# A change to a kernel

A Trainium2 kernel in raw Bass. Each change is traced through the code before it is run; then its result is given, and at the end why.

## The inputs

From the reference program:

~~~python
kernel_name = 'mk_flamingo_gated_d2_seqx_r4_9e2513'
~~~

The reference program's inputs, by name, type and shape:

~~~text
x: float32 [8, 256, 256]
ctx_1024: float32 [8, 120, 256]
mask_SxS2_fk0: float32 [256, 120]
g_xattn: float32 [2]
g_ffn: float32 [2]
L0_xattn_Wq: float32 [256, 256]
L0_xattn_Wkv: float32 [512, 256]
L0_xattn_Wout: float32 [256, 256]
L0_ffn_W_fc: float32 [1024, 256]
L0_ffn_b_fc: float32 [1024]
L0_ffn_A_fc: float32 [16, 256]
L0_ffn_B_fc: float32 [1024, 16]
L0_ffn_W_proj: float32 [256, 1024]
L0_ffn_b_proj: float32 [256]
L0_ffn_A_proj: float32 [16, 1024]
L0_ffn_B_proj: float32 [256, 16]
L1_xattn_Wq: float32 [256, 256]
L1_xattn_Wkv: float32 [256, 512]
L1_ffn_gate_query: float32 [16, 256]
L1_ffn_log_temp: float32 []
L1_ffn_w1: float32 [16, 256, 1024]
L1_ffn_b1: float32 [16, 1024]
L1_ffn_w2: float32 [16, 1024, 256]
L1_ffn_b2: float32 [16, 256]
~~~

## The kernel

This version passes the check below. Parts that the changes do not touch are left out, as marked.

~~~python
from contextlib import ExitStack
import concourse.bass as bass
from concourse import mybir
F32 = mybir.dt.float32
BF16 = mybir.dt.bfloat16
I32 = mybir.dt.int32
ALU = mybir.AluOpType
ACT = mybir.ActivationFunctionType
AX = mybir.AxisListType
P = 128
EPS = 1e-5
ROUND = 12582912.0
class Sig:
    def __init__(self, sem, per=0):
        self.sem, self.per, self.n = sem, per, 0
    def up(self, ins):
        self.n += 1
        ins.then_inc(self.sem, 1)
    def wait(self, eng, b, k):
        eng.wait_ge(self.sem, b * self.per + k)
def build(nc, x, ctx_1024, mask, g_xattn, g_ffn, wq0, wkv0, wout0, w_fc, b_fc, a_fc, bb_fc, w_proj, b_proj,
          a_proj, bb_proj, wq1, wkv1, gate_query, log_temp, w1, b1, w2, b2, out):
    B, S, D = x.shape
    C = ctx_1024.shape[1]
    H, A = 16, D // 16
    FF = w_fc.shape[0]
    E, _, DFF = w1.shape
    R = a_fc.shape[0]
    CAP = 64
    NT, KT, FT = S // P, D // P, FF // P
    T = B * NT
    EF = DFF // P
    ISQ = 1.0 / 16.0
    SINK = 6
    assert B * E == P and D == 256 and FF == DFF == 1024
    with ExitStack() as cx:
        def sb(name, shape, dt=F32):
            return cx.enter_context(nc.sbuf_tensor(name, shape, dt))
        def sem(name):
            return cx.enter_context(nc.semaphore(name))
        ident = sb("ident", [P, P])
        blk8 = sb("blk8", [P, B])
        blk = sb("blk", [P, P])
        iota_c = sb("iota_c", [P, CAP])
        iota_i = sb("iota_i", [P, CAP], I32)
        identb = sb("identb", [P, P], BF16)
        posB = sb("posB", [P, NT, B, E])
        affp = sb("affp", [P, NT, 3, B, E], BF16)
        G = sb("G", [P, 2, NT * B, CAP], BF16)
# ... lines 50 to 63 left out
        ARENA = 41984
        arena = sb("arena", [P, ARENA])
        at = [0]
        def carve(shape, dt=F32):
            n = 1
            for s in shape:
                n *= s
            words = n if dt != BF16 else (n + 1) // 2
            v = arena[:, at[0]:at[0] + words]
            at[0] += words
            assert at[0] <= ARENA, at[0]
            if dt != F32:
                v = v.bitcast(dt)
            names = "abcdef"[:len(shape)]
            if len(shape) == 1:
                return v
            return v.rearrange(f"p ({' '.join(names)}) -> p {' '.join(names)}",
                               **{c: s for c, s in zip(names, shape)})
# ... lines 82 to 84 left out
        wfn = carve([FT, D])
        wpn_at = at[0]
        wpn = carve([KT, FF])
        wq1s = carve([KT, D])
# ... lines 89 to 111 left out
        wsc = carve([4, 2])
        dense_end = at[0]
        LNS = ("attn0", "ffn0", "attn1", "ffn1")
        def norm_buffers():
            return carve([NT, D]), carve([KT, S]), carve([NT, 6]), carve([NT, 2]), carve([NT]), carve([NT])
# ... lines 117 to 122 left out
        PT = carve([2, 4, P])
# ... lines 124 to 128 left out
        ri1 = carve([NT])
        here, at[0] = at[0], wpn_at
        buf_b = norm_buffers()
        qTb = carve([KT, S])
        assert at[0] <= wpn_at + KT * FF
        at[0] = 0
        E1 = carve([NT, C])
        PT1 = carve([NT, P])
        assert at[0] <= B * D
        at[0] = here
        assert at[0] <= ARENA, at[0]
        ps = cx.enter_context(nc.psum_tensor("ps", [P, 8, 512], F32))
        def bank(n, words=512):
            return ps[:, n, 0:words]
        ld_misc, ld_w, ld_ffn, ld_x = sem("ld_misc"), sem("ld_w"), sem("ld_ffn"), sem("ld_x")
        const_ready = sem("const_ready")
        consts_made = sem("consts_made")
        absmax_ready, allmax_ready, quant_step = sem("absmax_ready"), sem("allmax_ready"), sem("quant_step")
        prep_mm, prep_ev = sem("prep_mm"), sem("prep_ev")
        gate_act = sem("gate_act")
        def sig(name, per):
            return Sig(sem(name), per)
        ln_dve = [sig(f"ln_dve_{n}", 7) for n in LNS]
        rstd_ready = [sig(f"rstd_{n}", 1) for n in LNS]
        xT_mm = [sig(f"xT_mm_{n}", 1) for n in LNS]
        xT_ready = [sig(f"xT_ready_{n}", 1) for n in LNS]
        kbd_ready = sig("kbd_ready", 2)
        q_mm, q_ready = sig("q_mm", 1), sig("q_ready", 1)
        s_mm, s_masked, s_max, s_sub, s_exp = (sig(n, 8) for n in ("s_mm", "s_masked", "s_max", "s_sub", "s_exp"))
        pT_mm, pT_ready, av_mm = sig("pT_mm", 8), sig("pT_ready", 8), sig("av_mm", 8)
        att_ready = sig("att_ready", 4)
        attT_mm, attT_ready, wo_mm, x_attn0 = sig("attT_mm", 1), sig("attT_ready", 1), sig("wo_mm", 1), sig("x_attn0", 1)
        h_mm, h_ready, f_mm, x_ffn0 = sig("h_mm", 4), sig("h_ready", 8), sig("f_mm", 1), sig("x_ffn0", 2)
        q1_mm, q1_ready, s1_mm, m1_ready, e1_ready = (sig(n, p) for n, p in (
            ("q1_mm", 1), ("q1_ready", 1), ("s1_mm", 1), ("m1_ready", 2), ("e1_ready", 2)))
        p1T_mm, p1T_ready, av1_mm, r1_ready, x_attn1 = (sig(n, p) for n, p in (
            ("p1T_mm", 1), ("p1T_ready", 1), ("av1_mm", 1), ("r1_ready", 2), ("x_attn1", 2)))
        xh_ready, xl_ready, g_mm, t_ready = (sig(n, 1) for n in ("xh_ready", "xl_ready", "g_mm", "t_ready"))
        N_MISC, N_W, N_FFN, N_X = 8, 6, 6, 4
        CONSTS = 12
        EV_K0 = 13
        route_dve, route_act, route_pe = Sig(sem("route_dve")), sem("route_act"), sem("route_pe")
        ROUTED = 53
        stored = sem("stored")
        ld_w1, ld_w2, ld_b2 = sig("ld_w1", 16), sig("ld_w2", 16), sig("ld_b2", 16)
        w1h_ready, w1l_ready, w2h_ready, w2l_ready = (sig(n, 2) for n in ("w1h_ready", "w1l_ready", "w2h_ready", "w2l_ready"))
        g_ready, g_mm2, xgh_ready, xgl_ready, gt_ready = (sig(n, p) for n, p in (
            ("g_ready", 1), ("g_mm2", 5), ("xgh_ready", 2), ("xgl_ready", 2), ("gt_ready", 2)))
        m1_mm, gelu_ready, hh_ready, hl_ready = (sig(n, EF) for n in ("m1_mm", "gelu_ready", "hh_ready", "hl_ready"))
        m2_mm, y_t, yh_ready, yl_ready = sig("m2_mm", 2), sig("y_t", 2), sig("yh_ready", 2), sig("yl_ready", 2)
        yg_ready = sig("yg_ready", 8)
        gs_ready, gst_mm = (sig(n, NT) for n in ("gs_ready", "gst_mm"))
        gt2_act, gt2_dve = (sig(n, 1) for n in ("gt2_act", "gt2_dve"))
        c_mm, out_ready = sig("c_mm", 1), sig("out_ready", 1)
        def psb(n):
            return ps[:, n, :].bitcast(BF16)
        at[0] = 0
        YH, YL = [carve([E // 2, B, D], BF16) for _ in range(2)]
        w1h_at = at[0]
        w1h, w1l = [carve([2, KT, DFF], BF16) for _ in range(2)]
        w2h, w2l = [carve([2, EF, D], BF16) for _ in range(2)]
        xgh, xgl = [carve([2, KT, B * CAP], BF16) for _ in range(2)]
        hh, hl = [carve([EF, B * CAP], BF16) for _ in range(2)]
        hf = carve([3, B * CAP])
        yt = carve([2, 2, D])
        yg = carve([2, 4, D])
        experts_end = at[0]
        at[0] = w1h_at
        GT = carve([2, NT, E // 2, P], BF16)
        Gs = carve([2, NT, E, CAP], BF16)
        assert at[0] <= w1h_at + 8192
        at[0] = 0
        ls = carve([NT * B])
        mxe = carve([NT * B])
        tn = carve([NT, B * E])
        ex = carve([NT, B * E])
        KA = carve([S])
        KB = carve([NT, P])
        lnU = carve([S])
        t6 = carve([S])
        aff = carve([S])
        wk = carve([S])
        posn = carve([S])
        blkB = carve([P])
        assert at[0] <= w1h_at and experts_end <= ARENA - 4096 - 512, (at[0], experts_end)
        w1r, w2r, b2b = (arena[:, ARENA - o:ARENA - o + w] for o, w in ((4608, 2048), (2560, 2048), (512, 512)))
        w1r = w1r.rearrange("p (k f) -> p k f", k=KT)
        w2r = w2r.rearrange("p (f d) -> p f d", f=EF)
        b2b = b2b.rearrange("p (a d) -> p a d", a=2)
        block = cx.enter_context(nc.Block())
        @block.sync
        def _(sp):
            def ld(dst, src, s):
                sp.dma_start(dst, src).then_inc(s, 16)
            xv = x.rearrange("b (n p) d -> p (b n) d", p=P)
            ld(ctxn[0:C], ctx_1024.rearrange("b c d -> c b d"), ld_w)
            ld(wnat[:, 0:2], wq0.rearrange("(j p) d -> p j d", p=P), ld_w)
            ld(wnat[:, 2:6], wkv0.rearrange("(j p) d -> p j d", p=P), ld_w)
            ld(wnat[:, 6:8], wout0.rearrange("(j p) d -> p j d", p=P), ld_w)
            ld(wq1s, wq1.rearrange("(k p) n -> p k n", p=P), ld_w)
            ld(wkv1s, wkv1.rearrange("(k p) n -> p k n", p=P), ld_w)
            ld(wfn, w_fc.rearrange("(j p) d -> p j d", p=P), ld_ffn)
            ld(wpn, w_proj.rearrange("(j p) d -> p j d", p=P), ld_ffn)
            ld(bfn, bb_fc.rearrange("(j p) r -> p j r", p=P), ld_ffn)
            ld(bpn, bb_proj.rearrange("(j p) r -> p j r", p=P), ld_ffn)
            ld(afc[0:R], a_fc, ld_ffn)
            ld(apj[0:R], a_proj, ld_ffn)
            for q in range(4):
                ld(xs[:, 4 * q:4 * q + 4, :], xv[:, 4 * q:4 * q + 4, :], ld_x)
            ld(maskr, mask.rearrange("(n p) c -> p n c", p=P), ld_misc)
            ld(gqn[0:E], gate_query, ld_misc)
            ld(b8n[0:FT], b_fc.rearrange("(j p) -> j p", p=P), ld_misc)
            ld(b1n[0:E], b1, ld_misc)
            ld(bpb, b_proj.rearrange("(a d) -> a d", a=1).broadcast_to([P, D]), ld_misc)
            ld(ltb, log_temp.rearrange("(a d) -> a d", a=1).broadcast_to([P, 1]), ld_misc)
            ld(gates4[:, 0:2], g_xattn.rearrange("(a d) -> a d", a=1).broadcast_to([P, 2]), ld_misc)
            ld(gates4[:, 2:4], g_ffn.rearrange("(a d) -> a d", a=1).broadcast_to([P, 2]), ld_misc)
        def run(eng, iteration, prologue=None):
            iteration(eng, 0, first=True, rest=False, ahead=True)
            with eng.Fori(1, B - 1) as i:
                iteration(eng, i, first=True, rest=True, ahead=True)
            iteration(eng, B - 1, first=True, rest=True, ahead=False)
            iteration(eng, B, first=False, rest=True, ahead=False)
        def pool_rstd(pool, L, b):
            _, _, _, _, vpe, y0 = buf_a if L == 0 else buf_b
            ln_dve[L].wait(pool, b, 5)
            rstd_ready[L].up(pool.tensor_tensor(y0, vpe, mhalf[:, :], ALU.pow))
        def pool_keys(pool, b):
            for m in range(KT):
                kb = k0T[:, m, bass.ds(b * C, C)] if not isinstance(b, int) else k0T[:, m, b * C:b * C + C]
                kbd_ready.up(pool.tensor_tensor(kbd[:, m], kb.unsqueeze(1).broadcast_to([P, 8, C]),
                                                blk8[:, :].unsqueeze(2).broadcast_to([P, 8, C]), ALU.mult))
        def pool_iteration(pool, i, first, rest, ahead):
            def sub(s):
                if first:
                    s_max.wait(pool, i, s + 1)
                    s_sub.up(pool.tensor_tensor(Tb[:, s % 2], Tb[:, s % 2],
                                                mx[:, s % 2].unsqueeze(2).broadcast_to([P, 4, C]), ALU.subtract))
            if rest:
                pool_rstd(pool, 1, i - 1)
            for s in range(6):
                sub(s)
            if rest:
                pool_rstd(pool, 2, i - 1)
            sub(6)
            sub(7)
            if ahead:
                pool_rstd(pool, 0, i + 1)
                pool_keys(pool, i + 1)
            if rest:
                pool_rstd(pool, 3, i - 1)
                ln_dve[3].wait(pool, i - 1, 7)
                xh_ready.up(pool.tensor_copy(tiles(xh, i - 1), buf_b[0]))
        def tiles(t, b):
            return t[:, bass.ds(b * NT, NT), :] if not isinstance(b, int) else t[:, b * NT:b * NT + NT, :]
        @block.gpsimd
        def _(pool):
            pool.memset(ident[:, :], 0.0).then_inc(consts_made, 1)
            pool.memset(blk8[:, :], 1.0).then_inc(consts_made, 1)
            pool.memset(blk[:, :], 1.0).then_inc(consts_made, 1)
            pool.iota(iota_i[:, :], [[1, CAP]], base=0, channel_multiplier=0).then_inc(consts_made, 1)
            pool.memset(mhalf[:, :], -0.5).then_inc(consts_made, 1)
            pool.wait_ge(consts_made, 5)
            pool.affine_select(out=ident[:, :], in_=ident[:, :], compare_op=ALU.not_equal, fill=1.0,
                               base=0, pattern=[[-1, P]], channel_multiplier=1).then_inc(consts_made, 1)
            pool.affine_select(out=blk8[:, :], in_=blk8[:, :], compare_op=ALU.is_ge, fill=0.0,
                               base=0, pattern=[[-E, B]], channel_multiplier=1).then_inc(consts_made, 1)
            pool.affine_select(out=blk[:, :], in_=blk[:, :], compare_op=ALU.is_ge, fill=0.0,
                               base=0, pattern=[[-E, B], [0, E]], channel_multiplier=1).then_inc(consts_made, 1)
            pool.tensor_copy(iota_c[:, :], iota_i[:, :]).then_inc(consts_made, 1)
            pool.wait_ge(consts_made, 6)
            pool.tensor_copy(identb[:, :], ident[:, :]).then_inc(consts_made, 1)
            pool.wait_ge(consts_made, 10)
            pool.affine_select(out=blk8[:, :], in_=blk8[:, :], compare_op=ALU.is_ge, fill=0.0,
                               base=E - 1, pattern=[[E, B]], channel_multiplier=-1).then_inc(consts_made, 1)
            pool.affine_select(out=blk[:, :], in_=blk[:, :], compare_op=ALU.is_ge, fill=0.0,
                               base=E - 1, pattern=[[E, B], [0, E]], channel_multiplier=-1).then_inc(consts_made, 1)
            pool.wait_ge(consts_made, CONSTS)
            pool.wait_ge(absmax_ready, 2)
            pool.partition_all_reduce(wsc[:, 0], wmx[:, :], P, bass.bass_isa.ReduceOp.max).then_inc(allmax_ready, 1)
            pool.wait_ge(prep_ev, EV_K0)
            pool_rstd(pool, 0, 0)
            pool_keys(pool, 0)
            run(pool, pool_iteration)
        def transpose(pe, dst, src, parts=P):
            return pe.transpose(dst, src, ident[0:parts, 0:parts])
        def pe_transposed(pe, L, b):
            xn = (buf_a if L == 0 else buf_b)[0]
            ln_dve[L].wait(pe, b, 7)
            for k in range(KT):
                for n in range(NT):
                    last = transpose(pe, bank(0 if L == 0 else 5)[:, k * S + n * P:k * S + n * P + P],
                                     xn[:, n, k * P:k * P + P])
            xT_mm[L].up(last)
        def project(pe, to, w, wcol, xT):
            for m in range(KT):
                for k in range(KT):
                    last = pe.matmul(bank(to)[:, m * S:m * S + S], w[:, k, wcol + m * P:wcol + m * P + P], xT[:, k, :],
                                     start=(k == 0), stop=(k == KT - 1))
            return last
        def col(t, k, b):
            return t[:, k, bass.ds(b * C, C)] if not isinstance(b, int) else t[:, k, b * C:b * C + C]
        def at_batch(t, b):
            return t[:, bass.ds(b, 1)] if not isinstance(b, int) else t[:, b:b + 1]
        def pe_queries(pe, b):
            xT_ready[0].wait(pe, b, 1)
            q_mm.up(project(pe, 0, w0T, 0, buf_a[1]))
        def pe_iteration(pe, i, first, rest, ahead):
            b, p = i, i - 1
            xT, xTb = buf_a[1], buf_b[1]
            def scores(s):
                n, g = s // 4, s % 4
                if s >= 2:
                    s_masked.wait(pe, b, s - 1)
                s_mm.up(pe.matmul(bank(1 + s % 2, 4 * C), qT[:, g // 2, n * P:n * P + P],
                                  kbd[:, g // 2, 4 * (g % 2):4 * (g % 2) + 4, :], start=True, stop=True))
            def weighted(s):
                n, g = s // 4, s % 4
                pT_ready.wait(pe, b, s + 1)
                if s == 4:
                    att_ready.wait(pe, b, 2)
                for h in range(4):
                    hh = 4 * g + h
                    last = pe.matmul(bank(4)[:, hh * (A + 1):(hh + 1) * (A + 1)], PT[0:C, s % 2, h, :],
                                     at_batch(V0, b)[0:C, :, hh, :].rearrange("p a c -> p (a c)"),
                                     start=True, stop=True)
                av_mm.up(last)
            def step(s):
                if not first:
                    return
                s_exp.wait(pe, b, s + 1)
# ... lines 360 to 368 left out
            def ffn_out(n, fs):
                h_ready.wait(pe, p, FT)
                for f in fs:
                    last = pe.matmul(bank(5)[:, n * D:n * D + D], hT[:, f, n * P:n * P + P], W2T[:, f, :],
                                     start=(f == 0), stop=(f == FT - 1))
                return last
# ... lines 375 to 402 left out
            if rest:
                xT_ready[2].wait(pe, p, 1)
                q1_mm.up(project(pe, 6, wq1s, 0, xTb))
            if ahead:
                pe_transposed(pe, 0, i + 1)
            step(7)
            if rest:
# ... lines 410 to 414 left out
                s1_mm.up(last)
            if ahead:
                pe_queries(pe, i + 1)
            if first:
# ... lines 419 to 424 left out
            if first:
                att_ready.wait(pe, b, 4)
                if ahead:
                    q_ready.wait(pe, i + 1, 1)
                for k in range(KT):
# ... lines 430 to 455 left out
            def group():
                if n[0] >= 8:
                    pe.wait_ge(prep_ev, n[0] - 7)
                n[0] += 1
                return (n[0] - 1) % 8
            def done(last):
                last.then_inc(prep_mm, 1)
            def put(g, c0, src, parts):
                w = src.shape[-1]
                return transpose(pe, bank(g)[0:w, c0:c0 + parts], src, parts)
# ... lines 466 to 545 left out
        def _(pe):
            pe_prep(pe)
            pe.wait_ge(prep_ev, 44)
            pe_transposed(pe, 0, 0)
            pe_queries(pe, 0)
            run(pe, pe_iteration)
        def dve_prep(dve):
            n = [0]
            def evac(ins_of, *args):
                dve.wait_ge(prep_mm, n[0] + 1)
                last = ins_of(n[0] % 8)
                last.then_inc(prep_ev, 1)
                n[0] += 1
# ... lines 559 to 565 left out
            def small(g):
                dve.tensor_copy(bfcT[:, :], bank(g)[:, 0:FT])
                dve.tensor_copy(gqT[:, :, :], bank(g)[:, 16:16 + KT * E].rearrange("p (k e) -> p k e", k=KT))
                return dve.tensor_copy(b1T[:, :, :], bank(g)[:, 64:64 + EF * E].rearrange("p (k e) -> p k e", k=EF))
# ... lines 570 to 574 left out
            def values(g, b):
                dve.tensor_copy(V0[0:C, b, :, 0:A], bank(g)[0:C, 0:D].rearrange("p (h a) -> p h a", h=H))
                return dve.tensor_copy(V1[0:C, b, :], bank(g)[0:C, D:2 * D])
# ... lines 578 to 614 left out
        def dve_norm(dve, L, b):
            xn, _, st, mv, vpe, y0 = buf_a if L == 0 else buf_b
            s = ln_dve[L]
            dve.memset(scratch[:, :], 0.0)
# ... lines 619 to 627 left out
            for n in range(NT):
                s.up(dve.tensor_scalar(xn[:, n, :], tiles(xs, b)[:, n, :], mv[:, n, 0:1], y0[:, n:n + 1],
                                       ALU.subtract, ALU.mult))
        def dve_iteration(dve, i, first, rest, ahead):
            b, p = i, i - 1
            xb, xp = tiles(xs, b) if first else None, tiles(xs, p) if rest else None
            def mask_max(s):
                if not first:
                    return
                s_mm.wait(dve, b, s + 1)
# ... lines 638 to 644 left out
            def normalise(n):
                if not first:
                    return
                av_mm.wait(dve, b, 4 * n + 4)
                o = bank(4)[:, 0:H * (A + 1)].rearrange("p (h a) -> p h a", h=H)
                att_ready.up(dve.reciprocal(rden[:, :], o[:, :, A]))
                att_ready.wait(dve, b, 2 * n + 1)
                att_ready.up(dve.tensor_tensor(att[:, n, :].rearrange("p (h a) -> p h a", h=H), o[:, :, 0:A],
                                               rden[:, :].unsqueeze(2).broadcast_to([P, H, A]), ALU.mult))
# ... lines 654 to 667 left out
            mask_max(7)
            if ahead:
                dve_norm(dve, 0, i + 1)
            if rest:
# ... lines 672 to 694 left out
            if rest:
                xh_ready.wait(dve, p, 1)
                xl_ready.up(dve.tensor_tensor(tiles(xl, p), buf_b[0], tiles(xh, p), ALU.subtract))
                g_mm.wait(dve, p, 1)
                tl = tlog[:, :, bass.ds(p, 1), :] if not isinstance(p, int) else tlog[:, :, p:p + 1, :]
                t_ready.up(dve.tensor_scalar(tl.rearrange("p n a e -> p n (a e)"),
                                             bank(7)[:, 0:NT * E].rearrange("p (n e) -> p n e", n=NT),
# ... lines 702 to 706 left out
        def _(dve):
            dve_prep(dve)
            dve.wait_ge(ld_x, 64)
            dve_norm(dve, 0, 0)
            run(dve, dve_iteration)
        def copy_512(act, dst, src):
            return act.activation(dst.rearrange("p k s -> p (k s)"), bank(src), ACT.Copy)
        def act_xT(act, L, b):
            xT_mm[L].wait(act, b, 1)
            xT_ready[L].up(copy_512(act, (buf_a if L == 0 else buf_b)[1], 0 if L == 0 else 5))
        def act_queries(act, b):
            q_mm.wait(act, b, 1)
            q_ready.up(copy_512(act, qT, 0))
        def act_iteration(act, i, first, rest, ahead):
            b, p = i, i - 1
            def transposed(s):
                if not first:
                    return
                pT_mm.wait(act, b, s + 1)
                if s >= 2:
                    av_mm.wait(act, b, s - 1)
                pT_ready.up(act.activation(PT[0:C, s % 2], bank(3)[0:C].rearrange("p (h q) -> p h q", h=4), ACT.Copy))
            def exps(s):
                if not first:
                    return
                s_sub.wait(act, b, s + 1)
                if s >= 2:
                    pT_mm.wait(act, b, s - 1)
                s_exp.up(act.activation(Eb[:, s % 2], Tb[:, s % 2], ACT.Exp, scale=ISQ))
# ... lines 736 to 752 left out
            if rest:
                q1_mm.wait(act, p, 1)
                q1_ready.up(copy_512(act, qTb, 6))
            if ahead:
                act_xT(act, 0, i + 1)
            transposed(7)
            if rest:
                m1_ready.wait(act, p, 2)
                for n in range(NT):
                    e1_ready.up(act.activation(E1[:, n, :], bank(7)[:, n * C:n * C + C], ACT.Exp,
                                               bias=nm1[:, n:n + 1], scale=ISQ, accum_out=sm1[:, n:n + 1]))
            if ahead:
                act_queries(act, i + 1)
            if rest:
                p1T_mm.wait(act, p, 1)
                p1T_ready.up(act.activation(PT1[0:C, :, :],
                                            bank(5)[0:C, 0:NT * P].rearrange("p (n q) -> p n q", n=NT), ACT.Copy))
            if first:
                attT_mm.wait(act, b, 1)
# ... lines 772 to 775 left out
        def _(act):
            act.wait_ge(ld_misc, 16 * N_MISC)
            act.activation(gates4[:, :], gates4[:, :], ACT.Tanh).then_inc(gate_act, 1)
            act.activation(ltb[:, :], ltb[:, :], ACT.Exp, scale=-1.0).then_inc(gate_act, 1)
            act.wait_ge(prep_ev, 44)
            act_xT(act, 0, 0)
            act_queries(act, 0)
            run(act, act_iteration)
        def nb(t):
            return t.rearrange("p (g e) -> p g e", e=E)
        @block.vector
        def _(dve):
            T0 = tlog[:, :, :, :].rearrange("p n b e -> p (n b) e")
            TN = tn.rearrange("p n (b e) -> p (n b) e", e=E)
            EX = ex.rearrange("p n (b e) -> p (n b) e", e=E)
            def step(ins):
                route_dve.n += 1
                ins.then_inc(route_dve.sem, 1)
                dve.wait_ge(route_dve.sem, route_dve.n)
            def bc(v, k=E):
                return v.unsqueeze(2).broadcast_to([P, NT * B, k])
            dve.wait_ge(t_ready.sem, B)
            step(dve.tensor_reduce(mxe[:, :], T0, AX.X, ALU.max))
            step(dve.tensor_tensor(TN, T0, bc(mxe), ALU.subtract))
            dve.wait_ge(route_act, 1)
            step(dve.tensor_reduce(ls[:, :], EX, AX.X, ALU.add))
            dve.wait_ge(route_act, 2)
            step(dve.tensor_tensor(TN, TN, bc(ls), ALU.subtract))
            dve.wait_ge(route_pe, 1)
            step(dve.tensor_reduce(rm[:, 0:1], bank(0)[:, 0:S], AX.X, ALU.max))
            step(dve.tensor_scalar(rm[:, 1:2], rm[:, 0:1], -1.0, None, ALU.mult))
            dve.wait_ge(route_act, 3)
            step(dve.reciprocal(rm[:, 3:4], rm[:, 2:3]))
            step(dve.tensor_scalar(Bd[:, :], blk8[:, :], rm[:, 3:4], None, ALU.mult))
            for it in range(SINK - 2):
                dve.wait_ge(route_pe, 3 + 2 * it)
                step(dve.reciprocal(ra[:, :], bank(1)[:, 0:NT * B]))
                dve.wait_ge(route_pe, 4 + 2 * it)
                step(dve.tensor_tensor_reduce(out=vt[:, :], in0=bank(2)[:, 0:B], in1=blk8[:, :], scale=1.0,
                                              scalar=0.0, op0=ALU.mult, op1=ALU.add, accum_out=rm[:, 2:3]))
                step(dve.reciprocal(rm[:, 3:4], rm[:, 2:3]))
                step(dve.tensor_scalar(Bd[:, :], blk8[:, :], rm[:, 3:4], None, ALU.mult))
            step(dve.tensor_scalar(blkB[:, :], blk[:, :], rm[:, 3:4], None, ALU.mult))
            dve.wait_ge(route_act, 5)
            step(dve.tensor_tensor(t6[:, :], bank(0)[:, 0:S], lnU[:, :], ALU.subtract))
            dve.wait_ge(route_act, 6)
            step(dve.reciprocal(rm[:, 5:6], rm[:, 4:5]))
            step(dve.tensor_scalar(aff[:, :], aff[:, :], rm[:, 5:6], None, ALU.mult))
            src = aff
            for _ in range(CAP // 8):
                step(dve.max(m8[:, :], src[:, :]))
                step(dve.match_replace(out=wk[:, :], in_to_replace=m8[:, :], in_values=src[:, :], imm_value=-1.0))
                src = wk
            step(dve.tensor_scalar(wk[:, :], wk[:, :], 0.0, None, ALU.is_lt))
            step(dve.memset(lnU[:, :], 1.0))
            step(dve.tensor_tensor_scan(posn[:, :], lnU[:, :], wk[:, :], 0.0, ALU.mult, ALU.add))
            step(dve.tensor_tensor(posn[:, :], posn[:, :], wk[:, :], ALU.mult))
            dve.wait_ge(route_pe, 3 + 2 * (SINK - 2) + 1)
            pv = posB[:, :, :, :].rearrange("p n b e -> p n (b e)")
            step(dve.tensor_scalar(pv, bank(1)[:, 0:S].rearrange("p (n j) -> p n j", n=NT), 1.0, None, ALU.subtract))
            A3 = [affp[:, :, i].rearrange("p n b e -> p n (b e)") for i in range(3)]
            AB = bank(2)[:, 0:S].rearrange("p (n j) -> p n j", n=NT)
            step(dve.tensor_copy(A3[0], AB))
            step(dve.tensor_tensor(tn, AB, A3[0], ALU.subtract))
            step(dve.tensor_copy(A3[1], tn))
            step(dve.tensor_tensor(A3[2], tn, A3[1], ALU.subtract))
            assert route_dve.n == ROUTED
        @block.scalar
        def _(act):
            act.wait_ge(route_dve.sem, 2)
            act.activation(ex.rearrange("p n j -> p (n j)"), tn.rearrange("p n j -> p (n j)"), ACT.Exp).then_inc(route_act, 1)
            act.wait_ge(route_dve.sem, 3)
            act.activation(ls[:, :], ls[:, :], ACT.Ln).then_inc(route_act, 1)
            act.wait_ge(route_dve.sem, 6)
            act.activation(KA[:, :], bank(0)[:, 0:S], ACT.Exp, bias=rm[:, 1:2], accum_out=rm[:, 2:3]).then_inc(route_act, 1)
            act.wait_ge(route_pe, 2)
            act.activation(KB.rearrange("p n j -> p (n j)"), bank(3)[:, 0:S], ACT.Copy).then_inc(route_act, 1)
            act.wait_ge(route_pe, 3 + 2 * (SINK - 2))
            act.activation(lnU[:, :], bank(4)[:, 0:S], ACT.Ln).then_inc(route_act, 1)
            act.wait_ge(route_dve.sem, 26)
            act.activation(aff[:, :], t6[:, :], ACT.Exp, bias=rm[:, 1:2], accum_out=rm[:, 4:5]).then_inc(route_act, 1)
        @block.tensor
        def _(pe):
            pe.wait_ge(route_dve.sem, 4)
            for n in range(NT):
                last = transpose(pe, bank(0)[:, n * P:n * P + P], tn[:, n, :])
            last.then_inc(route_pe, 1)
            pe.wait_ge(route_act, 3)
            for n in range(NT):
                last = transpose(pe, bank(3)[:, n * P:n * P + P], KA[:, n * P:n * P + P])
            last.then_inc(route_pe, 1)
            for it in range(SINK - 2):
                pe.wait_ge(route_dve.sem, 8 + 4 * it)
                for n in range(NT):
                    last = pe.matmul(bank(1)[:, n * B:n * B + B], KA[:, n * P:n * P + P], Bd[:, :], start=True, stop=True)
                last.then_inc(route_pe, 1)
                if it == 0:
                    pe.wait_ge(route_act, 4)
                pe.wait_ge(route_dve.sem, 9 + 4 * it)
                for n in range(NT):
                    last = pe.matmul(bank(2)[:, 0:B], KB[:, n, :], ra[:, n * B:n * B + B], start=(n == 0), stop=(n == NT - 1))
                last.then_inc(route_pe, 1)
            pe.wait_ge(route_dve.sem, 25)
            pe.matmul(bank(4)[:, 0:S], blkB[:, :], KA[:, :], start=True, stop=True).then_inc(route_pe, 1)
            pe.wait_ge(route_dve.sem, 48)
            for k, t in ((1, posn), (2, aff)):
                for n in range(NT):
                    last = transpose(pe, bank(k)[:, n * P:n * P + P], t[:, n * P:n * P + P])
            last.then_inc(route_pe, 1)
        def one(t, i, n=1):
            return bass.ds(i, n) if not isinstance(i, int) else slice(i, i + n)
        HB = (0, 1, 7)
        w1_dram = w1.rearrange("e (k p) f -> p e k f", p=P)
        w2_dram = w2.rearrange("e (f p) d -> p e f d", p=P)
        @block.sync
        def _(sp):
            def load(e, par):
                if not (isinstance(e, int) and e == 0):
                    w1h_ready.wait(sp, e - 1, 2)
                    w1l_ready.wait(sp, e - 1, 2)
                sp.dma_start(w1r, w1_dram[:, one(w1, e)].rearrange("p a k f -> p (a k) f")).then_inc(ld_w1.sem, 16)
                if not (isinstance(e, int) and e == 0):
                    w2h_ready.wait(sp, e - 1, 2)
                    w2l_ready.wait(sp, e - 1, 2)
                sp.dma_start(w2r, w2_dram[:, one(w2, e)].rearrange("p a f d -> p (a f) d")).then_inc(ld_w2.sem, 16)
                if not (isinstance(e, int) and e < 2):
                    y_t.wait(sp, e - 2, 2)
                sp.dma_start(b2b[:, par], b2[one(b2, e)].broadcast_to([P, D])).then_inc(ld_b2.sem, 16)
            load(0, 0)
            load(1, 1)
            with sp.Fori(1, E // 2) as j:
                load(2 * j, 0)
                load(2 * j + 1, 1)
            with sp.Fori(0, B) as b:
                out_ready.wait(sp, b, 1)
                sp.dma_start(out.rearrange("b (n p) d -> p b n d", p=P)[:, one(out, b)].rearrange("p a n d -> p (a n) d"),
                             tiles(xs, b)).then_inc(stored, 16)
            sp.wait_ge(stored, 16 * B)
        @block.gpsimd
        def _(pool):
            def prepare(e, par):
                for k in range(KT):
                    w1h_ready.wait(pool, e, k + 1)
                    w1l_ready.up(pool.tensor_tensor(w1l[:, par, k], w1r[:, k], w1h[:, par, k], ALU.subtract))
                for p in range(2):
                    w2h_ready.wait(pool, e, p + 1)
                    w2l_ready.up(pool.tensor_tensor(w2l[:, par, 4 * p:4 * p + 4], w2r[:, 4 * p:4 * p + 4],
                                                    w2h[:, par, 4 * p:4 * p + 4], ALU.subtract))
            def outputs(e, par, pair):
                q = slice(64 * par, 64 * par + 64)
                if not (isinstance(e, int) and e == E - 1):
                    w2l_ready.wait(pool, e + 1, 2)
                for pr in range(2):
                    yh_ready.wait(pool, e, pr + 1)
                    yl_ready.up(pool.tensor_tensor(
                        YL[q, one(YL, pair), 4 * pr:4 * pr + 4, :].rearrange("p a b d -> p (a b) d"), yg[q, pr],
                        YH[q, one(YH, pair), 4 * pr:4 * pr + 4, :].rearrange("p a b d -> p (a b) d"), ALU.subtract))
                yl_ready.wait(pool, e, 2)
            prepare(0, 0)
            with pool.Fori(0, E // 2 - 1) as j:
                prepare(2 * j + 1, 1)
                outputs(2 * j, 0, j)
                prepare(2 * j + 2, 0)
                outputs(2 * j + 1, 1, j)
            prepare(E - 1, 1)
            outputs(E - 2, 0, E // 2 - 1)
            outputs(E - 1, 1, E // 2 - 1)
        @block.tensor
        def _(pe):
            def gather(e, par):
                def rows(k, src, to):
                    for b in range(B):
                        for n in range(NT):
                            last = pe.matmul(bank(to)[:, b * CAP:(b + 1) * CAP],
                                             src[:, b * NT + n, k * P:k * P + P], G[:, par, n * B + b, :],
                                             start=(n == 0), stop=(n == NT - 1))
                    g_mm2.up(last)
                g_ready.wait(pe, e, 1)
                rows(0, xh, 2)
                rows(0, xl, 3)
                if not (isinstance(e, int) and e == 0):
                    gelu_ready.wait(pe, e - 1, EF - 2)
                rows(1, xh, 7)
                if not (isinstance(e, int) and e == 0):
                    gt_ready.wait(pe, e - 1, 2)
                for t in range(4):
                    for n in range(NT):
                        last = pe.matmul(bank(6)[:, t * 8:t * 8 + 6],
                                         G[:, par, n * B + 2 * t:n * B + 2 * t + 2, :].rearrange("p b c -> p (b c)"),
                                         affp[:, n, :, 2 * t:2 * t + 2, one(affp, e)].rearrange("p i b a -> p i (b a)"),
                                         start=(n == 0), stop=(n == NT - 1))
                g_mm2.up(last)
                xgh_ready.wait(pe, e, 1)
                rows(1, xl, 2)
            def expert(e, par, ahead, pair=0):
                xgh_ready.wait(pe, e, 2)
                xgl_ready.wait(pe, e, 2)
                w1h_ready.wait(pe, e, 2)
                w1l_ready.wait(pe, e, 2)
                for f in range(EF):
                    if f >= 3:
                        gelu_ready.wait(pe, e, f - 2)
                    first = True
                    for wp, xp in ((w1h, xgh), (w1h, xgl), (w1l, xgh)):
                        for k in range(KT):
                            last = pe.matmul(bank(HB[f % 3]), wp[:, par, k, f * P:f * P + P], xp[:, par, k, :],
                                             start=first, stop=(wp is w1l and k == KT - 1))
                            first = False
                    m1_mm.up(last)
                if ahead:
                    gather(e + 1, 1 - par)
                hl_ready.wait(pe, e, EF)
                w2h_ready.wait(pe, e, 2)
                w2l_ready.wait(pe, e, 2)
                for t in range(4):
                    if t % 2 == 0 and not (isinstance(e, int) and e == 0):
                        y_t.wait(pe, e - 1, t // 2 + 1)
                    for f in range(EF):
                        for hp, wp in ((hh, w2h), (hh, w2l), (hl, w2h)):
                            last = pe.matmul(bank(4 + t // 2)[:, (t % 2) * D:(t % 2) * D + D],
                                             hp[:, f, t * P:t * P + P], wp[:, par, f, :],
                                             start=(f == 0 and wp is w2h and hp is hh),
                                             stop=(f == EF - 1 and hp is hl))
                    if t % 2:
                        m2_mm.up(last)
            gather(0, 0)
            expert(0, 0, True)
            with pe.Fori(0, E // 2 - 1) as j:
                expert(2 * j + 1, 1, True, j)
                expert(2 * j + 2, 0, True, j + 1)
            expert(E - 1, 1, False, E // 2 - 1)
            def places(b, par):
                for n in range(NT):
                    gs_ready.wait(pe, b, n + 1)
                    for r in range(E // 2):
                        last = pe.transpose(psb(2 * par + n)[:, r * P:r * P + P],
                                            Gs[:, par, n, 2 * r:2 * r + 2, :].rearrange("p e c -> p (e c)"), identb[:, :])
                    gst_mm.up(last)
            def combine(b, par):
                for n in range(NT):
                    (gt2_act, gt2_dve)[n].wait(pe, b, 1)
                    for r in range(E // 2):
                        for Y in (YH, YL):
                            last = pe.matmul(bank(4 + par)[:, n * D:n * D + D], GT[:, par, n, r, :],
                                             Y[:, r, one(Y, b), :].rearrange("p a d -> p (a d)"),
                                             start=(r == 0 and Y is YH), stop=(r == E // 2 - 1 and Y is YL))
                c_mm.up(last)
            places(0, 0)
            yl_ready.wait(pe, E - 1, 2)
            with pe.Fori(0, B // 2 - 1) as j:
                places(2 * j + 1, 1)
                combine(2 * j, 0)
                places(2 * j + 2, 0)
                combine(2 * j + 1, 1)
            places(B - 1, 1)
            combine(B - 2, 0)
            combine(B - 1, 1)
        @block.vector
        def _(dve):
            def onehot(e, par):
                if not (isinstance(e, int) and e < 2):
                    g_mm2.wait(dve, e - 2, 5)
                g_ready.up(dve.tensor_tensor(
                    G[:, par], posB[:, :, :, one(posB, e)].rearrange("p n b a -> p (n b) a").broadcast_to([P, NT * B, CAP]),
                    iota_c[:, :].unsqueeze(1).broadcast_to([P, NT * B, CAP]), ALU.is_equal))
            def onehots_of_batch(b, par):
                for n in range(NT):
                    gs_ready.up(dve.tensor_tensor(
                        Gs[:, par, n], posB[:, n, one(posB, b)].rearrange("p a e -> p (a e)").unsqueeze(2).broadcast_to([P, E, CAP]),
                        iota_c[:, :].unsqueeze(1).broadcast_to([P, E, CAP]), ALU.is_equal))
            def prepare(e, par, piece):
                if piece == 2:
                    onehot(e, par)
            def gathered(e, par):
                g_mm2.wait(dve, e, 2)
                xgl_ready.up(dve.tensor_copy(xgl[:, par, 0, :], bank(3)))
                g_mm2.wait(dve, e, 4)
                gv = bank(6)[:, 0:32].rearrange("p (t i b) -> p t i b", t=4, b=2)
                for half in range(2):
                    q = slice(64 * half, 64 * half + 64)
                    gt_ready.up(dve.tensor_reduce(gt[q, par, :], gv[q, :, 0:3, half], AX.X, ALU.add))
                g_mm2.wait(dve, e, 5)
                xgl_ready.up(dve.tensor_copy(xgl[:, par, 1, :], bank(2)))
            def expert(e, par, ahead, pair=0):
                for f in range(EF):
                    gelu_ready.wait(dve, e, f + 1)
                    hh_ready.up(dve.tensor_copy(hh[:, f, :], hf[:, f % 3, :]))
                    hh_ready.wait(dve, e, f + 1)
                    hl_ready.up(dve.tensor_tensor(hl[:, f, :], hf[:, f % 3, :], hh[:, f, :], ALU.subtract))
                    if ahead and f % 2 == 1:
                        prepare(e + 1, 1 - par, f // 2)
                if ahead:
                    gathered(e + 1, 1 - par)
                ld_b2.wait(dve, e, 16)
                for pr in range(2):
                    m2_mm.wait(dve, e, pr + 1)
                    y_t.up(dve.tensor_tensor(yt[:, pr], bank(4 + pr).rearrange("p (t d) -> p t d", t=2),
                                             b2b[:, par].unsqueeze(1).broadcast_to([P, 2, D]), ALU.add))
                    yg_ready.wait(dve, e, 4 * pr + 4)
                    q = slice(64 * par, 64 * par + 64)
                    yh_ready.up(dve.tensor_scalar(
                        YH[q, one(YH, pair), 4 * pr:4 * pr + 4, :].rearrange("p a b d -> p (a b) d"), yg[q, pr],
                        1.0, None, ALU.mult))
            for piece in range(4):
                prepare(0, 0, piece)
            gathered(0, 0)
            expert(0, 0, True)
            with dve.Fori(0, E // 2 - 1) as j:
                expert(2 * j + 1, 1, True, j)
                expert(2 * j + 2, 0, True, j + 1)
            expert(E - 1, 1, False, E // 2 - 1)
            def places(b, par):
                onehots_of_batch(b, par)
                gst_mm.wait(dve, b, 2)
                gt2_dve.up(dve.tensor_copy(GT[:, par, 1].rearrange("p r q -> p (r q)"), psb(2 * par + 1)))
            def finish(b, par):
                c_mm.wait(dve, b, 1)
                xb = tiles(xs, b)
                out_ready.up(dve.scalar_tensor_tensor(
                    out=xb, in0=bank(4 + par).rearrange("p (n d) -> p n d", n=NT), scalar=gates4[:, 3:4], in1=xb,
                    op0=ALU.mult, op1=ALU.add))
            places(0, 0)
            with dve.Fori(0, B // 2 - 1) as j:
                places(2 * j + 1, 1)
                finish(2 * j, 0)
                places(2 * j + 2, 0)
                finish(2 * j + 1, 1)
            places(B - 1, 1)
            finish(B - 2, 0)
            finish(B - 1, 1)
        @block.scalar
        def _(act):
            def prepare(e, par, piece):
                if piece == 0:
                    ld_w1.wait(act, e, 16)
                if piece == 2:
                    ld_w2.wait(act, e, 16)
                if piece < 2:
                    w1h_ready.up(act.activation(w1h[:, par, piece], w1r[:, piece], ACT.Copy))
                else:
                    p = piece - 2
                    w2h_ready.up(act.activation(w2h[:, par, 4 * p:4 * p + 4], w2r[:, 4 * p:4 * p + 4], ACT.Copy))
            def gathered(e, par):
                for k, src in ((0, 2), (1, 7)):
                    g_mm2.wait(act, e, 2 * k + 1)
                    xgh_ready.up(act.activation(xgh[:, par, k, :], bank(src), ACT.Copy))
            def expert(e, par, ahead, pair=0):
                for f in range(EF):
                    m1_mm.wait(act, e, f + 1)
                    if f >= 3:
                        hl_ready.wait(act, e, f - 2)
                    gelu_ready.up(act.activation(hf[:, f % 3, :], bank(HB[f % 3]), ACT.Gelu_apprx_tanh,
                                                 bias=b1T[:, f, one(b1T, e)]))
                    if ahead and f % 2 == 0:
                        prepare(e + 1, 1 - par, f // 2)
                if ahead:
                    gathered(e + 1, 1 - par)
                for pr in range(2):
                    y_t.wait(act, e, pr + 1)
                    if not (isinstance(e, int) and e == 0):
                        yl_ready.wait(act, e - 1, pr + 1)
                    for i in range(4):
                        t, half = 2 * pr + i // 2, i % 2
                        q, o = slice(64 * half, 64 * half + 64), slice(64 * par, 64 * par + 64)
                        yg_ready.up(act.activation(yg[o, pr, i, :], yt[q, pr, i // 2, :], ACT.Copy,
                                                   scale=gt[q, par, t:t + 1]))
            for piece in range(4):
                prepare(0, 0, piece)
            gathered(0, 0)
            expert(0, 0, True)
            with act.Fori(0, E // 2 - 1) as j:
                expert(2 * j + 1, 1, True, j)
                expert(2 * j + 2, 0, True, j + 1)
            expert(E - 1, 1, False, E // 2 - 1)
            def places(b, par):
                gst_mm.wait(act, b, 1)
                gt2_act.up(act.activation(GT[:, par, 0].rearrange("p r q -> p (r q)"), psb(2 * par), ACT.Copy))
            places(0, 0)
            with act.Fori(0, B // 2 - 1) as j:
                places(2 * j + 1, 1)
                places(2 * j + 2, 0)
            places(B - 1, 1)
_INS = ["x", "ctx_1024", "mask_SxS2_fk0", "g_xattn", "g_ffn", "L0_xattn_Wq", "L0_xattn_Wkv", "L0_xattn_Wout",
        "L0_ffn_W_fc", "L0_ffn_b_fc", "L0_ffn_A_fc", "L0_ffn_B_fc", "L0_ffn_W_proj", "L0_ffn_b_proj",
        "L0_ffn_A_proj", "L0_ffn_B_proj", "L1_xattn_Wq", "L1_xattn_Wkv", "L1_ffn_gate_query", "L1_ffn_log_temp",
        "L1_ffn_w1", "L1_ffn_b1", "L1_ffn_w2", "L1_ffn_b2"]
def kernel(**inputs):
    import numpy as np
    import concourse.bacc as bacc
    from concourse.bass_utils import run_bass_kernel_spmd
    nc = bacc.Bacc("TRN2", target_bir_lowering=False, num_devices=1)
    arrays, args = {}, []
    for name in _INS:
        a = np.ascontiguousarray(inputs[name])
        a = a.reshape(a.shape or (1,))
        arrays[f"in_{name}"] = a
        args.append(nc.dram_tensor(f"in_{name}", a.shape, mybir.dt.from_np(a.dtype), kind="ExternalInput").ap())
    shape = inputs["x"].shape
    args.append(nc.dram_tensor("out_0", shape, F32, kind="ExternalOutput").ap())
    build(nc, *args)
    r = run_bass_kernel_spmd(nc, [arrays], core_ids=[0])
    return r.results[0]["out_0"]
~~~

## The check

Each version is built for the chip and then run in the instruction-level simulator with its race detector on. The run must end, and the outputs must be finite and agree with the reference within bounds. A version can fail by a data race, a semaphore race, a deadlock, NaN or inf, wrong values, a read of memory that it has not written, or a refusal by the build. The simulator fills memory that was never written with NaN and refuses most reads of bytes that still belong to an earlier tile. The race detector takes semaphore waits and drains, with what follows from them, as order. Queue order serves between TensorE's matmuls and transposes, except in the row-tile case below; on another engine it does not order a compute instruction's write after an earlier compute instruction's read, whatever the distance. It also counts as data races, when nothing orders them, two engines on one PSUM bank and 32-partition quadrant, reads included; two matmuls from different row tiles of one tiling mode into one bank and quadrant; and two Pool instructions in which different Q7 cores both read or both write the same 16 partitions, the cores being counted from each operand's start partition. A wait on an engine's compute instruction covers its earlier compute instructions. Most reads of SBUF or PSUM bytes last written under another tensor's name are refused, padding included.

## Change 1, to the kernel above

~~~diff
--- before.py
+++ after.py
@@ -193,10 +193,6 @@
         yt = carve([2, 2, D])
         yg = carve([2, 4, D])
         experts_end = at[0]
-        at[0] = w1h_at
-        GT = carve([2, NT, E // 2, P], BF16)
-        Gs = carve([2, NT, E, CAP], BF16)
-        assert at[0] <= w1h_at + 8192
         at[0] = 0
         ls = carve([NT * B])
         mxe = carve([NT * B])
@@ -212,6 +208,8 @@
         blkB = carve([P])
         assert at[0] <= w1h_at and experts_end <= ARENA - 4096 - 512, (at[0], experts_end)
         w1r, w2r, b2b = (arena[:, ARENA - o:ARENA - o + w] for o, w in ((4608, 2048), (2560, 2048), (512, 512)))
+        Gs = w1r.bitcast(BF16).rearrange("p (i n e c) -> p i n e c", i=2, n=NT, e=E)
+        GT = w2r.bitcast(BF16).rearrange("p (i n r q) -> p i n r q", i=2, n=NT, r=E // 2)
         w1r = w1r.rearrange("p (k f) -> p k f", k=KT)
         w2r = w2r.rearrange("p (f d) -> p f d", f=EF)
         b2b = b2b.rearrange("p (a d) -> p a d", a=2)
@@ -942,6 +940,13 @@
             outputs(E - 1, 1, E // 2 - 1)
         @block.tensor
         def _(pe):
+            def places(b, par):
+                for n in range(NT):
+                    gs_ready.wait(pe, b, n + 1)
+                    for r in range(E // 2):
+                        last = pe.transpose(psb(2 - 2 * par + n)[:, r * P:r * P + P],
+                                            Gs[:, par, n, 2 * r:2 * r + 2, :].rearrange("p e c -> p (e c)"), identb[:, :])
+                    gst_mm.up(last)
             def gather(e, par):
                 def rows(k, src, to):
                     for b in range(B):
@@ -984,6 +989,8 @@
                     m1_mm.up(last)
                 if ahead:
                     gather(e + 1, 1 - par)
+                else:
+                    places(0, 0)
                 hl_ready.wait(pe, e, EF)
                 w2h_ready.wait(pe, e, 2)
                 w2l_ready.wait(pe, e, 2)
@@ -1004,14 +1011,9 @@
                 expert(2 * j + 1, 1, True, j)
                 expert(2 * j + 2, 0, True, j + 1)
             expert(E - 1, 1, False, E // 2 - 1)
-            def places(b, par):
-                for n in range(NT):
-                    gs_ready.wait(pe, b, n + 1)
-                    for r in range(E // 2):
-                        last = pe.transpose(psb(2 * par + n)[:, r * P:r * P + P],
-                                            Gs[:, par, n, 2 * r:2 * r + 2, :].rearrange("p e c -> p (e c)"), identb[:, :])
-                    gst_mm.up(last)
             def combine(b, par):
+                if not (isinstance(b, int) and b < 2):
+                    out_ready.wait(pe, b - 2, 1)
                 for n in range(NT):
                     (gt2_act, gt2_dve)[n].wait(pe, b, 1)
                     for r in range(E // 2):
@@ -1020,9 +1022,12 @@
                                              Y[:, r, one(Y, b), :].rearrange("p a d -> p (a d)"),
                                              start=(r == 0 and Y is YH), stop=(r == E // 2 - 1 and Y is YL))
                 c_mm.up(last)
-            places(0, 0)
             yl_ready.wait(pe, E - 1, 2)
-            with pe.Fori(0, B // 2 - 1) as j:
+            places(1, 1)
+            combine(0, 0)
+            places(2, 0)
+            combine(1, 1)
+            with pe.Fori(1, B // 2 - 1) as j:
                 places(2 * j + 1, 1)
                 combine(2 * j, 0)
                 places(2 * j + 2, 0)
@@ -1043,9 +1048,6 @@
                     gs_ready.up(dve.tensor_tensor(
                         Gs[:, par, n], posB[:, n, one(posB, b)].rearrange("p a e -> p (a e)").unsqueeze(2).broadcast_to([P, E, CAP]),
                         iota_c[:, :].unsqueeze(1).broadcast_to([P, E, CAP]), ALU.is_equal))
-            def prepare(e, par, piece):
-                if piece == 2:
-                    onehot(e, par)
             def gathered(e, par):
                 g_mm2.wait(dve, e, 2)
                 xgl_ready.up(dve.tensor_copy(xgl[:, par, 0, :], bank(3)))
@@ -1062,10 +1064,14 @@
                     hh_ready.up(dve.tensor_copy(hh[:, f, :], hf[:, f % 3, :]))
                     hh_ready.wait(dve, e, f + 1)
                     hl_ready.up(dve.tensor_tensor(hl[:, f, :], hf[:, f % 3, :], hh[:, f, :], ALU.subtract))
-                    if ahead and f % 2 == 1:
-                        prepare(e + 1, 1 - par, f // 2)
+                    if ahead and f == 0:
+                        onehot(e + 1, 1 - par)
                 if ahead:
                     gathered(e + 1, 1 - par)
+                else:
+                    w1l_ready.wait(dve, e, 2)
+                    onehots_of_batch(0, 0)
+                    onehots_of_batch(1, 1)
                 ld_b2.wait(dve, e, 16)
                 for pr in range(2):
                     m2_mm.wait(dve, e, pr + 1)
@@ -1076,31 +1082,31 @@
                     yh_ready.up(dve.tensor_scalar(
                         YH[q, one(YH, pair), 4 * pr:4 * pr + 4, :].rearrange("p a b d -> p (a b) d"), yg[q, pr],
                         1.0, None, ALU.mult))
-            for piece in range(4):
-                prepare(0, 0, piece)
+            onehot(0, 0)
             gathered(0, 0)
             expert(0, 0, True)
             with dve.Fori(0, E // 2 - 1) as j:
                 expert(2 * j + 1, 1, True, j)
                 expert(2 * j + 2, 0, True, j + 1)
             expert(E - 1, 1, False, E // 2 - 1)
-            def places(b, par):
-                onehots_of_batch(b, par)
+            def transposed(b, par):
                 gst_mm.wait(dve, b, 2)
-                gt2_dve.up(dve.tensor_copy(GT[:, par, 1].rearrange("p r q -> p (r q)"), psb(2 * par + 1)))
+                gt2_dve.up(dve.tensor_copy(GT[:, par, 1].rearrange("p r q -> p (r q)"), psb(3 - 2 * par)))
             def finish(b, par):
                 c_mm.wait(dve, b, 1)
                 xb = tiles(xs, b)
                 out_ready.up(dve.scalar_tensor_tensor(
                     out=xb, in0=bank(4 + par).rearrange("p (n d) -> p n d", n=NT), scalar=gates4[:, 3:4], in1=xb,
                     op0=ALU.mult, op1=ALU.add))
-            places(0, 0)
+            transposed(0, 0)
             with dve.Fori(0, B // 2 - 1) as j:
-                places(2 * j + 1, 1)
+                transposed(2 * j + 1, 1)
+                onehots_of_batch(2 * j + 2, 0)
                 finish(2 * j, 0)
-                places(2 * j + 2, 0)
+                transposed(2 * j + 2, 0)
+                onehots_of_batch(2 * j + 3, 1)
                 finish(2 * j + 1, 1)
-            places(B - 1, 1)
+            transposed(B - 1, 1)
             finish(B - 2, 0)
             finish(B - 1, 1)
         @block.scalar
@@ -1149,9 +1155,12 @@
             expert(E - 1, 1, False, E // 2 - 1)
             def places(b, par):
                 gst_mm.wait(act, b, 1)
-                gt2_act.up(act.activation(GT[:, par, 0].rearrange("p r q -> p (r q)"), psb(2 * par), ACT.Copy))
-            places(0, 0)
-            with act.Fori(0, B // 2 - 1) as j:
+                if not (isinstance(b, int) and b < 2):
+                    c_mm.wait(act, b - 2, 1)
+                gt2_act.up(act.activation(GT[:, par, 0].rearrange("p r q -> p (r q)"), psb(2 - 2 * par), ACT.Copy))
+            for b in range(3):
+                places(b, b % 2)
+            with act.Fori(1, B // 2 - 1) as j:
                 places(2 * j + 1, 1)
                 places(2 * j + 2, 0)
             places(B - 1, 1)
~~~

### Trace

1. Hunks in order.
 - (a) Carves: `GT`, `Gs` leave `w1h_at`.
 - (b) `Gs` becomes a BF16 view of `w1r`, `GT` of `w2r`.
 - (c) PE `places` is moved up, with banks `2 - 2 * par + n`: par 0 uses banks 2,3 and par 1 uses 0,1.
 - (d) `expert` with `ahead` false calls `places(0, 0)` after its first matmuls.
 - (e) `combine` gains an `out_ready` wait for `b - 2`; trips 0 and 1 are peeled.
 - (f) DVE `onehot(e + 1)` moves from f=5 to f=0.
 - (g) DVE writes `Gs` for batches 0 and 1 inside the last expert, after `w1l_ready`.
 - (h) DVE `transposed` replaces `places`; one-hots of later batches go between the copies.
 - (i) ACT `places` gains a `c_mm` wait; its loop is peeled.

2. Shapes. `xs` is loaded as 16 tiles, `B * E == P`, and `tiles` has NT per batch. With B=8, NT=2, E=16, `Gs` needs 2·2·16·64 = 4096 BF16 and `GT` 2·2·8·128 = 4096. Each raw buffer is 2048 words, which is 4096 BF16. More generally E·CAP and (E/2)·P are equal, so both views match each other. `bitcast` on an arena slice followed by `rearrange` is the form `carve` uses, and the tensor name stays `arena`. No space is added.

3. Can `Gs` overwrite `w1r` while it is still needed? The last load is e=15. ACT waits `ld_w1`, copies to `w1h` and raises `w1h_ready`; Pool waits `w1h_ready.wait(pool, e, k + 1)` for each k, then subtracts, reading `w1r`, and raises `w1l_ready`. DVE's `w1l_ready.wait(dve, e, 2)` is the value 15·2+2 = 32, the final one. So the DMA write, both ACT reads and both Pool reads precede the one-hots. The sync queue's last trip is j=7, loads 14 and 15, so no later DMA writes there.

4. Can `GT` overwrite `w2r` too soon, with no wait printed beside it? ACT's `places(0)` follows its e=15 `y_t.wait`. `y_t` comes from DVE after `m2_mm.wait`; PE raised `m2_mm` after `w2l_ready.wait(pe, e, 2)`; Pool raised that after reading `w2r` and after `w2h_ready`. The chain also orders ACT's own earlier reads of `w2r`, so queue order is not needed. DVE's half of `GT` follows its own `m2_mm.wait`. Closed by the `w2l_ready` wait in the PE's `expert`.

5. Are banks 2 and 3 free when `places(0, 0)` runs in expert 15? Gather 15 wrote bank 2, bank 3 and bank 2 again. ACT's bank 2 read precedes `xgh_ready`; DVE's reads of 3 and 2 precede `xgl_ready`. PE waits both at count 2 at the head of `expert(15)`. Meanwhile gelu reads banks 0, 1, 7, which are different banks. Closed.

6. Does the early `places(0, 0)` block? PE has issued all eight first-layer groups by then. DVE needs gelu 0..7, which need only those groups and `hl_ready`; then `w1l_ready` is already required by PE at expert start; then four `gs_ready` increments (values 1..4). PE needs 1 and 2. It then takes `hl_ready` and runs the second layer. No cycle. The two batches' one-hots write par 0 and par 1, disjoint.

7. Banks 0,1 for `places(1, 1)`: in expert 15, f=6 used bank 0 and f=7 bank 1. PE's `hl_ready.wait(pe, e, EF)` implies every gelu read is complete. `combine(0, 0)` and `combine(1, 1)` write banks 4 and 5, last read by DVE for `y_t`; `yl_ready.wait(pe, E - 1, 2)` implies both `yh_ready`, which follow both `y_t`. That wait also covers `YH` and `YL`.

8. Bank reuse by transposes. `places(2, 0)` writes banks 2,3 after PE's `combine(0, 0)` waited `gt2_act` and `gt2_dve` at 1, hence after both copies. Middle trip j=1: `places(3, 1)` follows `combine(1, 1)`; `places(4, 0)` follows `combine(2, 0)`. Last: `places(7, 1)` follows `combine(5, 1)`. ACT reads bank 2-2par after `gst_mm` count 1 while PE may write the neighbouring bank, never the same one; DVE reads `psb(3 - 2 * par)` after count 2. The indices of all three engines agree.

9. `Gs` reuse. DVE trip 0: `transposed(0)` has waited `gst_mm` 2, so `onehots_of_batch(2, 0)` is safe; `transposed(1, 1)` waited 4 before batch 3 is written. Trip j=2 writes 6 and 7 after `transposed(5)` and `transposed(6)`, whose waits cover the reads of batches 4 and 5. Batches 0..7 are each written once, so `gs_ready` ends at 16, and PE's last wait is 7·2+2 = 16.

10. `GT` reuse. On ACT, `c_mm.wait(act, b - 2, 1)` precedes `GT[:, par, 0]` for b≥2. On DVE there is no such line in `transposed`; is half 1 exposed? `transposed(2j+2)` follows `finish(2j)`, which waits `c_mm` for 2j. `transposed(2j+1)` for j≥1 follows the previous trip's `finish(2j-1)`. `transposed(7)` follows `finish(5)`. Closed by the `c_mm` wait in `finish`.

11. Output banks: `combine(2, 0)` overwrites bank 4 that `finish(0)` reads; the new wait is `out_ready` ≥ 1. `combine(7)` waits ≥ 6, that is `finish(5)`. DVE increments in batch order, so no value is ambiguous. Symbolic `2*j - 2` resembles the sync queue's `y_t.wait(sp, e - 2, 2)`.

12. Cycle test over the pipelined end. Trip 0: DVE waits places 1, writes one-hots 2, waits combine 0; PE places 1, combine 0 (needs copies 0), places 2 (needs one-hots 2), combine 1 (needs copies 1). ACT copies 0, 1, then waits `c_mm` 1 and copies 2. PE j=1: places 3 needs one-hots 3, which DVE gives after places 2; combine 2 needs copies 2 and `finish(0)`, both before it. Nothing PE waits on depends on its own later work. ACT's batches: 0,1,2, then 3..6 in trips 1 and 2, then 7.

13. Early `onehot`: at f=0 of expert e, `onehot(e + 1, 1 - par)` writes `G` last read by gather e-1; the wait is `g_mm2` for e-1 at 5, the fifth increment, after all reads. Gather e-1 ran long before, so no stall cycle. `onehot(1, 1)` needs none. `onehot(15, 1)` waits for gather 13. Every e from 0 to 15 is produced once.

14. Weighing: no fault was found. The riskiest new access is the aliasing of `Gs` on `w1r` during expert 15, closed by `w1l_ready.wait(dve, e, 2)`; next is `GT` on `w2r`, closed through `w2l_ready`, `m2_mm` and `y_t`. The forecast is that the version passes.

Verdict before the run: it passes the check (chance of passing: 90 in 100).

### Result

The version passed the check.

## Why change 1 passed

A near version failed with a data race:

~~~text
PsumBankConflict: PSUM bank conflict (core 0): PE WRITE(ps) and the earlier DVE READ(ps) both use PSUM bank 5, partitions 0-31, and nothing orders them: the earlier instruction is DVE instruction #1088 and engine PE is only synchronized with DVE instructions through #1087.
[cut]
~~~

From that version to this one:

~~~diff
--- before.py
+++ after.py
@@ -1013,4 +1013,6 @@
             expert(E - 1, 1, False, E // 2 - 1)
             def combine(b, par):
+                if not (isinstance(b, int) and b < 2):
+                    out_ready.wait(pe, b - 2, 1)
                 for n in range(NT):
                     (gt2_act, gt2_dve)[n].wait(pe, b, 1)
@@ -1022,5 +1024,9 @@
                 c_mm.up(last)
             yl_ready.wait(pe, E - 1, 2)
-            with pe.Fori(0, B // 2 - 1) as j:
+            places(1, 1)
+            combine(0, 0)
+            places(2, 0)
+            combine(1, 1)
+            with pe.Fori(1, B // 2 - 1) as j:
                 places(2 * j + 1, 1)
                 combine(2 * j, 0)
@@ -1150,7 +1156,10 @@
             def places(b, par):
                 gst_mm.wait(act, b, 1)
+                if not (isinstance(b, int) and b < 2):
+                    c_mm.wait(act, b - 2, 1)
                 gt2_act.up(act.activation(GT[:, par, 0].rearrange("p r q -> p (r q)"), psb(2 - 2 * par), ACT.Copy))
-            places(0, 0)
-            with act.Fori(0, B // 2 - 1) as j:
+            for b in range(3):
+                places(b, b % 2)
+            with act.Fori(1, B // 2 - 1) as j:
                 places(2 * j + 1, 1)
                 places(2 * j + 2, 0)
~~~

The easiest break is at the tail, on PSUM bank 5: `combine(B - 1, 1)` writes the bank that `finish(5)` reads. The kernel above wrote each batch's one-hots in `places`, after the earlier finishes: batch 7's came after `finish(5)`, so PE's `gs_ready` wait in `places(7)` carried the order.

The change moves `onehots_of_batch(2 * j + 3, 1)` ahead of `finish(2 * j + 1, 1)`. At j = 2 batch 7's one-hots precede `finish(5)`. PE then reaches `combine(7)` through `places(7)` and `combine(6)`. Its first half, n = 0, waits only for `gt2_act`; the `gt2_dve` wait, which follows `finish(5)`, comes only at n = 1.

The near version lacks `out_ready.wait(pe, b - 2, 1)`. Its message has PE writing bank 5, synchronized through DVE #1087 while the read is #1088. That is likely the last one-hot of batch 7 and then `finish(5)`; the message does not name the pair. With the line, `combine(7)` waits for `out_ready` at 6. Only trip j = 0, which holds batches 0 and 1, is peeled, so that the looped wait starts at b = 2.

The added ACT `c_mm` wait looks redundant: PE issues `places(b)` after `combine(b - 2)` (removing it alone: not run). The deciding rule, two engines on one bank and quadrant need order, comes from the check and the message; the Trainium skill also calls it a hardware error.

The trace in hindsight. The forecast was right. Step 11 decided it: it names the bank reuse and counts `combine(7)` to `out_ready` at 6, which is 5 + 1. It did not show that this line is indispensable only at the tail, and step 14 ranked the `Gs` and `GT` aliases as riskier; the near run points to bank 5 instead. Step 1(e) is wrong that trips 0 and 1 are peeled: only trip j = 0 is, with batches 0 and 1, as step 12 has it, and nothing rests on the slip. The pass agrees with steps 3 and 4 on the aliased buffers, steps 6 and 12 on deadlock, and steps 8 to 10 on reuse, for this simulated run only. No step rested on left-out lines.

To carry over. When producer work is moved ahead of an accumulator's reader, check whether a wait on that work was what ordered the bank's next write, and trace the last, unlooped trip up to the first matmul.
